# Gated cross-attention block with layer norm and gated tanh feed-forward

A Trainium2 kernel in raw Bass, and a series of changes to it. Each change is traced through the code, then its result is given.

The kernel works through pairs of batch rows in a software pipeline: in turn t one pair's queries and values are projected while attention, the output projection and the feed-forward run for earlier pairs, and each turn has eight units of four heads. Operands of the main products are split into float32r high and low halves; for the activations ACT writes the high half and the vector engine the low one, and SP spreads those of the queries and keys by DMA into `q_parts` and `k_blocks`. Scores go to `ps_s`, the vector engine takes `negs` and the row minimum, ACT does the Exp, gpsimd multiplies by the reciprocal in `weigh`, and the tensor engine transposes the weights and applies them to the values. Three PSUM banks `ps_m` are shared by eight steps per turn, and `bank_of` waits for the reader of the bank's previous contents. Outside the setup, every hand-over between engines is a semaphore whose awaited count is computed from the pair, and for attention also from the unit.

## The inputs

The reference program's inputs, by name, type and shape:

~~~text
x: float32 [128, 128, 256]
ctx_1024: float32 [128, 128, 256]
mask_1x1xSxS2_ik0: int32 [1, 1, 128, 128]
g_xattn: float32 [1]
g_ffn: float32 [1]
L0_xattn_Wv: float32 [256, 256]
L0_xattn_bv: float32 [256]
L0_xattn_Wk: float32 [256, 256]
L0_xattn_bk: float32 [256]
L0_xattn_Wq: float32 [256, 256]
L0_xattn_bq: float32 [256]
L0_xattn_Wo: float32 [256, 256]
L0_xattn_bo: float32 [256]
L0_ffn_weight: float32 [256, 256]
L0_ffn_aux_weight1: float32 [256, 256]
L0_ffn_aux_weight2: float32 [256, 256]
L0_ffn_bias: float32 [256]
~~~

## The kernel

This version passes the check below.

~~~python
from contextlib import ExitStack
import concourse.bass as bass
from concourse import mybir
F32 = mybir.dt.float32
F32R = mybir.dt.float32r
I32 = mybir.dt.int32
ACT = mybir.ActivationFunctionType
ALU = mybir.AluOpType
AX = mybir.AxisListType
P = 128
E = 256
KT = E // P
H = 16
D = E // H
HT = P // D
G = 4
HALF = P // 2
GROUPS = H // G
PAIR = 2
TOK = PAIR * P
UNITS = PAIR * GROUPS
SLOT = 2 * D
EPS = 1e-5
FAR = 2.0 ** 100
def gated_xattn_block(nc, x, ctx, mask, g_xattn, g_ffn, Wv, bv, Wk, bk, Wq, bq, Wo, bo,
                      W1, W2, W3, b_ffn, out):
    N = x.shape[0]
    NP = N // PAIR
    BODY = 4
    x_v = x.rearrange("(p b) s e -> s p b e", b=PAIR)
    ctx_v = ctx.rearrange("(p b) s e -> s p b e", b=PAIR)
    out_v = out.rearrange("(p b) s e -> s p b e", b=PAIR)
    with ExitStack() as stack:
        def sb(name, shape, dt=F32):
            return stack.enter_context(nc.sbuf_tensor(name, shape, dt))
        def psum(name, shape):
            return stack.enter_context(nc.psum_tensor(name, shape, F32))
        def sem(name):
            return stack.enter_context(nc.semaphore(name))
        ident = sb("ident", [P, P])
        mask_i = sb("mask_i", [P, P], I32)
        far = sb("far", [P, P])
        wq_raw, wk_raw, wv_raw = (sb(n, [P, KT, E]) for n in ("wq_raw", "wk_raw", "wv_raw"))
        wq_s, wk_s, wv_s, wo_s, wf_s = (sb(n, [P, 2, KT, E], F32R) for n in ("wq_s", "wk_s", "wv_s", "wo_s", "wf_s"))
        wo_raw, w1_s, w2_s, w3_s = (sb(n, [P, KT, E]) for n in ("wo_raw", "w1_s", "w2_s", "w3_s"))
        wo_g = sb("wo_g", [P, KT, E])
        wq_neg, wk_sorted = sb("wq_neg", [P, KT, E]), sb("wk_sorted", [P, KT, E])
        bqk_raw, bqk_sorted = sb("bqk_raw", [1, 2, E]), sb("bqk_sorted", [1, 2, E])
        bqk = sb("bqk", [P, 2, KT])
        wT_s = sb("wT_s", [P, KT, E])
        w23_s = sb("w23_s", [P, KT, E])
        w123_s = sb("w123_s", [P, KT, E])
        bv_s = sb("bv_s", [P, KT])
        bo_raw = sb("bo_raw", [1, E])
        bv_wide = sb("bv_wide", [P, KT, P])
        bo_g = sb("bo_g", [P, E])
        bf_raw = sb("bf_raw", [1, E])
        bf_low = sb("bf_low", [1, E], F32R)
        bf_rows = sb("bf_rows", [P, E], F32R)
        ones_sq = sb("ones_sq", [P, P], F32R)
        c_zero, c_eps, c_minus_half, c_three_halves = (sb(n, [P, 2 * PAIR]) for n in (
            "c_zero", "c_eps", "c_minus_half", "c_three_halves"))
        ones_row = sb("ones_row", [1, P])
        gates = sb("gates", [P, 2])
        tgates = sb("tgates", [P, 2])
        x_in = [sb(f"x_in{i}", [P, PAIR, E]) for i in range(BODY)]
        ctx_in = [sb(f"ctx_in{i}", [P, PAIR, E]) for i in range(2)]
        xn = sb("xn", [P, PAIR, E])
        xT = sb("xT", [P, 2, KT, TOK], F32R)
        cT = sb("cT", [P, 2, KT, TOK], F32R)
        qT = sb("qT", [P, 2, KT, TOK], F32R)
        kT = sb("kT", [P, 2, KT, TOK], F32R)
        q_parts = [sb(f"q_parts{i}", [P, 2, KT, TOK], F32R) for i in range(2)]
        k_blocks = [sb(f"k_blocks{i}", [P, 2 * KT, HT, TOK], F32R) for i in range(2)]
        v_gap = [sb(f"v_gap{i}", [P, PAIR, H // 2, 3, D]) for i in range(2)]
        y = [sb(f"y{i}", [P, PAIR, E]) for i in range(2)]
        yn = sb("yn", [P, PAIR, E])
        yT = sb("yT", [P, 2, KT, TOK], F32R)
        th = sb("th", [P, PAIR, E])
        res = [sb(f"res{i}", [P, PAIR, E]) for i in range(2)]
        stat6 = sb("stat6", [P, 2, PAIR, 6])
        stat2 = sb("stat2", [P, 2, PAIR, 2])
        ln_t = sb("ln_t", [P, 5, 2 * PAIR])
        negs = [sb(f"negs{i}", [P, G, P]) for i in range(2)]
        neg_max = [sb(f"neg_max{i}", [P, G]) for i in range(2)]
        probs = [sb(f"probs{i}", [P, G, P]) for i in range(4)]
        den = [sb(f"den{i}", [P, G]) for i in range(4)]
        den_r = [sb(f"den_r{i}", [P, G]) for i in range(4)]
        att = [sb(f"att{i}", [P, G, P]) for i in range(2)]
        attT = [sb(f"attT{i}", [P, G, P]) for i in range(2)]
        aT = sb("aT", [P, 2, KT, TOK], F32R)
        ps_s = [psum(f"ps_s{i}", [P, G, P]) for i in range(2)]
        ps_attT = [psum(f"ps_attT{i}", [P, G, P]) for i in range(2)]
        ps_a = psum("ps_a", [P, KT, TOK])
        ps_m = [psum(f"ps_m{i}", [P, 512]) for i in range(3)]
        STEPS = ("v", "cT", "q", "o", "k", "yT", "f", "xT")
        BANK = {name: i % len(ps_m) for i, name in enumerate(STEPS)}
        first_landed = sem("first_landed")
        later_landed = sem("later_landed")
        consts_ready = sem("consts_ready")
        setup_pe = sem("setup_pe")
        setup_act = sem("setup_act")
        setup_dve = sem("setup_dve")
        x_landed = [sem(f"x_landed{i}") for i in range(BODY)]
        ctx_landed = [sem(f"ctx_landed{i}") for i in range(2)]
        q_landed = [sem(f"q_landed{i}") for i in range(2)]
        blocks_landed = [sem(f"blocks_landed{i}") for i in range(2)]
        out_stored = [sem(f"out_stored{i}") for i in range(2)]
        (stat1_ready, xn_ready, xT_done, xT_high, xT_ready, cT_done, cT_high, cT_ready, k_done,
         k_high, k_ready, q_done, q_high, q_ready, v_done, v_ready, s_done, negs_ready, probs_ready,
         den_ready, att_ready, attT_done, attT_by_act, attT_by_dve, pv_done, aT_high, aT_ready,
         o_done, y_ready, stat2_ready, yn_ready, yT_done, yT_high, yT_ready, f_done, th_ready,
         res_ready, dve_step, pool_step, scores_seen, x_biased, bias_landed) = (sem(n) for n in (
             "stat1_ready", "xn_ready", "xT_done", "xT_high", "xT_ready", "cT_done", "cT_high",
             "cT_ready", "k_done", "k_high", "k_ready", "q_done", "q_high", "q_ready", "v_done",
             "v_ready", "s_done", "negs_ready", "probs_ready", "den_ready", "att_ready",
             "attT_done", "attT_by_act", "attT_by_dve", "pv_done", "aT_high", "aT_ready", "o_done",
             "y_ready", "stat2_ready", "yn_ready", "yT_done", "yT_high", "yT_ready", "f_done",
             "th_ready", "res_ready", "dve_step", "pool_step", "scores_seen", "x_biased", "bias_landed"))
        CONSTS = 7
        FIRST, LATER = 16 * 9, 16 * 6
        (SORTED, SETUP_HIGH, SETUP_LOW, SETUP_Q, BIAS_QK, W2_T, W23, W1_T, W123, OUT_BIAS, LATER_HIGH, BF_LOW,
         LATER_LOW) = range(1, 14)
        block = stack.enter_context(nc.Block())
        class Pair:
            def __init__(self, quot, rem):
                self.quot, self.rem = quot + rem // BODY if rem // BODY else quot, rem % BODY
                self.n = self.quot * BODY + self.rem if self.rem else self.quot * BODY
                self.known = isinstance(self.n, int)
            def times(self, per, plus):
                return self.quot * (BODY * per) + (self.rem * per + plus)
            def lap(self, ring, per):
                return self.quot * (BODY // ring * per) + (self.rem // ring + 1) * per
            def back(self, k):
                return Pair(self.quot, self.rem - k)
            def exists(self):
                return not self.known or 0 <= self.n < NP
        def turns(eng, body):
            for t in range(BODY):
                body(Pair(0, t))
            with eng.Fori(1, NP // BODY - 1) as i:
                for r in range(BODY):
                    body(Pair(i, r))
            for t in range(NP - BODY, NP + 3):
                body(Pair(t // BODY, t % BODY))
        def wait(eng, semaphore, value):
            if not isinstance(value, int) or value > 0:
                eng.wait_ge(semaphore, value)
        def unit(b, u):
            return b.back(-(u // UNITS)), u % UNITS
        BY_ACT = (2, 3, 7)
        BY_DVE = tuple(u for u in range(UNITS) if u not in BY_ACT)
        def copied(b, u):
            for semaphore, units in ((attT_by_act, BY_ACT), (attT_by_dve, BY_DVE)):
                if u in units:
                    return semaphore, b.times(len(units), units.index(u) + 1)
        @block.sync
        def _(sp):
            def load_weight(dst, src, landed):
                sp.dma_start(dst[:], src.rearrange("(k p) n -> p k n", p=P)).then_inc(landed, 16)
            def load_first():
                for dst, src in ((wk_raw, Wk), (wv_raw, Wv), (wq_raw, Wq)):
                    load_weight(dst, src, first_landed)
                for i, src in enumerate((bq, bk)):
                    sp.dma_start(bqk_raw[:, i, :], src.rearrange("(a n) -> a n", a=1)).then_inc(first_landed, 16)
                sp.dma_start(bv_s[:], bv.rearrange("(k p) -> p k", p=P), allow_slow_non_contiguous=True).then_inc(first_landed, 16)
                for j, src in enumerate((g_xattn, g_ffn)):
                    sp.dma_start(gates[:, j:j + 1], src.rearrange("(a n) -> a n", a=1).to_broadcast([P, 1])).then_inc(first_landed, 16)
                sp.dma_start(mask_i[:], mask[0, 0]).then_inc(first_landed, 16)
            def load_later():
                for dst, src in ((w2_s, W2), (w3_s, W3), (w1_s, W1), (wo_raw, Wo)):
                    load_weight(dst, src, later_landed)
                for dst, src in ((bo_raw, bo), (bf_raw, b_ffn)):
                    sp.dma_start(dst[:], src.rearrange("(a n) -> a n", a=1)).then_inc(later_landed, 16)
            def early(value, most):
                return value if isinstance(value, int) else sp.snap(value, min_val=0, max_val=most)
            def load_x(p):
                n = early(p.n, NP - 1)
                wait(sp, y_ready, p.times(1, -3))
                sp.dma_start(x_in[p.rem][:], x_v[:, bass.ds(n, 1)].rearrange("s p b e -> s (p b) e")).then_inc(x_landed[p.rem], 16)
            def load_ctx(p):
                n = early(p.n, NP - 1)
                wait(sp, cT_done, p.times(1, -1))
                sp.dma_start(ctx_in[p.rem % 2][:], ctx_v[:, bass.ds(n, 1)].rearrange("s p b e -> s (p b) e")).then_inc(ctx_landed[p.rem % 2], 16)
            def spread(p):
                sp.wait_ge(k_ready, p.times(1, 1))
                for h in range(HT):
                    rows = slice(h * D, (h + 1) * D)
                    sp.dma_start(k_blocks[p.rem % 2][rows, :, h, :].bitcast(F32),
                                 kT[rows, :, :, :].rearrange("d a m n -> d (a m) n").bitcast(F32)).then_inc(blocks_landed[p.rem % 2], 16)
                for h in range(HT):
                    rows, other = slice(h * D, (h + 1) * D), (h + HT // 2) % HT * D
                    sp.dma_start(k_blocks[p.rem % 2][other:other + D, 0:KT, h, :].bitcast(F32),
                                 kT[rows, 0, :, :].bitcast(F32)).then_inc(blocks_landed[p.rem % 2], 16)
            def spread_q(p):
                sp.wait_ge(q_ready, p.times(1, 1))
                for odd in range(2):
                    own, other = slice(odd * HALF, (odd + 1) * HALF), slice((1 - odd) * HALF, (2 - odd) * HALF)
                    for part, rows in ((0, own), (1, other)):
                        sp.dma_start(q_parts[p.rem % 2][rows, odd, :, :].bitcast(F32),
                                     qT[own, part, :, :].bitcast(F32)).then_inc(q_landed[p.rem % 2], 16)
            def store(p):
                n, written = early(p.n, NP - 1), early(p.times(1, 1), NP)
                sp.wait_ge(res_ready, written)
                sp.dma_start(out_v[:, bass.ds(n, 1)].rearrange("s p b e -> s (p b) e"), res[p.rem % 2][:]).then_inc(out_stored[p.rem % 2], 16)
            def body(t):
                if t.known and t.n == 0:
                    load_ctx(t)
                    load_x(t)
                    load_first()
                    load_ctx(t.back(-1))
                    load_x(t.back(-1))
                    load_later()
                    sp.wait_ge(consts_ready, CONSTS)
                    spread(t)
                if t.known and t.n == 1:
                    sp.wait_ge(setup_dve, BF_LOW)
                    sp.dma_start(bf_rows[1:2, :].bitcast(F32), bf_low[:].bitcast(F32)).then_inc(bias_landed, 16)
                if t.back(-2).exists():
                    load_ctx(t.back(-2))
                if t.exists():
                    spread_q(t)
                if t.back(-2).exists():
                    load_x(t.back(-2))
                if t.back(-1).exists():
                    spread(t.back(-1))
                if t.back(3).exists():
                    store(t.back(3))
            turns(sp, body)
            for o in out_stored:
                sp.wait_ge(o, 16 * (NP // 2))
        @block.gpsimd
        def _(pool):
            nc.gpsimd.memset(ident[:], 0.0).then_inc(consts_ready, 1)
            for tile, value in ((c_zero, 0.0), (c_eps, EPS), (c_minus_half, -0.5), (c_three_halves, 1.5)):
                nc.gpsimd.memset(tile[:], value)
            nc.gpsimd.memset(ones_row[:], 1.0)
            nc.gpsimd.memset(ones_sq[:].bitcast(F32), 1.0)
            nc.gpsimd.memset(bf_rows[:].bitcast(F32), 0.0).then_inc(consts_ready, 1)
            pool.wait_ge(consts_ready, 2)
            nc.gpsimd.affine_select(out=ident[:], in_=ident[:], compare_op=ALU.not_equal, fill=1.0, base=0,
                                    pattern=[[-1, P]], channel_multiplier=1).then_inc(consts_ready, 1)
            for i in range(2):
                nc.gpsimd.memset(v_gap[i][:].rearrange("p a b c d -> p (a b c d)"), 0.0).then_inc(consts_ready, 1)
            for i in range(2):
                nc.gpsimd.memset(k_blocks[i][:].rearrange("p a b c -> p (a b c)").bitcast(F32), 0.0).then_inc(consts_ready, 1)
            def rstd_steps(before, first, last):
                vp, r, a, b, nm = (ln_t[:, j, :] for j in range(5))
                moments = stat2[:].rearrange("p a b z -> p (a b) z")
                mean, var = moments[:, :, 0], moments[:, :, 1]
                steps = ((vp, var, c_eps[:], ALU.add), (r, vp, c_minus_half[:], ALU.pow),
                         (a, r, r, ALU.mult), (b, a, vp, ALU.mult), (a, b, c_minus_half[:], ALU.mult),
                         (b, a, c_three_halves[:], ALU.add), (r, r, b, ALU.mult),
                         (a, mean, r, ALU.mult), (nm, c_zero[:], a, ALU.subtract))
                assert len(steps) == RSTD
                for i in range(first, last):
                    nc.gpsimd.tensor_tensor(*steps[i]).then_inc(pool_step, 1)
                    pool.wait_ge(pool_step, before + i + 1)
            def normalise(which, dst, src, ready, i):
                j = which * PAIR + i
                nc.gpsimd.tensor_scalar(dst[:, i, :], src[:, i, :], ln_t[:, 1, j:j + 1], ln_t[:, 4, j:j + 1],
                                        ALU.mult, ALU.add).then_inc(ready, 1)
            RSTD = 9
            def weigh(b, u):
                pool.wait_ge(den_ready, b.times(UNITS, u + 1))
                wait(pool, attT_done, b.times(UNITS, u - 1))
                nc.gpsimd.tensor_tensor(att[u % 2][:], probs[u % 4][:], den_r[u % 4][:].unsqueeze(2).to_broadcast([P, G, P]),
                                        ALU.mult).then_inc(att_ready, 1)
            def body(t):
                nxt, b, c = t.back(-1), t.back(1), t.back(2)
                before = t.times(RSTD, RSTD)
                if t.known and t.n == 0:
                    pool.wait_ge(x_landed[0], 16)
                    pool.wait_ge(stat1_ready, 1)
                    rstd_steps(0, 0, RSTD)
                    for i in range(PAIR):
                        normalise(0, xn, x_in[0], xn_ready, i)
                for u in range(UNITS):
                    if u == 4 and (nxt.exists() or c.exists()):
                        if nxt.exists():
                            wait(pool, xT_done, nxt.times(1, 0))
                            pool.wait_ge(x_landed[nxt.rem], nxt.lap(BODY, 16))
                            pool.wait_ge(stat1_ready, nxt.times(1, 1))
                        if c.exists():
                            wait(pool, yT_done, c.times(1, 0))
                            pool.wait_ge(y_ready, c.times(1, 1))
                            pool.wait_ge(stat2_ready, c.times(1, 1))
                        rstd_steps(before, 0, 5)
                    if u == 5 and (nxt.exists() or c.exists()):
                        rstd_steps(before, 5, RSTD)
                    if u == 1 and b.exists():
                        if b.known and b.n == 0:
                            pool.wait_ge(setup_dve, OUT_BIAS)
                        nc.gpsimd.tensor_tensor(x_in[b.rem][:], x_in[b.rem][:], bo_g[:].unsqueeze(1).to_broadcast([P, PAIR, E]),
                                                ALU.add).then_inc(x_biased, 1)
                    for i in range(PAIR):
                        if u == 7 and c.exists():
                            normalise(1, yn, y[c.rem % 2], yn_ready, i)
                        if u == 6 and nxt.exists():
                            normalise(0, xn, x_in[nxt.rem], xn_ready, i)
                    if unit(b, u + 1)[0].exists():
                        weigh(*unit(b, u + 1))
            turns(pool, body)
        @block.tensor
        def _(pe):
            read_by = {"xT": (xT_ready, -1), "v": (v_ready, 0), "q": (q_ready, 0), "o": (y_ready, 2), "f": (th_ready, 3),
                       "cT": (cT_ready, -1), "yT": (yT_ready, 3), "k": (k_ready, -1)}
            def bank_of(name, t):
                k, turn, bank = STEPS.index(name), t, BANK[name]
                while True:
                    k -= 1
                    if k < 0:
                        k, turn = len(STEPS) - 1, turn.back(1)
                    if turn.known and turn.n < -1:
                        return ps_m[bank]
                    semaphore, lag = read_by[STEPS[k]]
                    if BANK[STEPS[k]] == bank and turn.back(lag).exists():
                        pe.wait_ge(semaphore, turn.back(lag).times(1, 1))
                        return ps_m[bank]
            def transposes(dst, src):
                for k in range(KT):
                    for b in range(PAIR):
                        last = nc.tensor.transpose(dst[:, k * TOK + b * P:k * TOK + (b + 1) * P], src[b][:, k * P:(k + 1) * P], ident[:])
                return last
            PARTS = ((0, 0), (0, 1), (1, 0))
            def project_T(dst, w, src):
                for m in range(KT):
                    terms = [(k, a, b) for k in range(KT) for a, b in PARTS]
                    for n, (k, a, b) in enumerate(terms):
                        last = nc.tensor.matmul(dst[:, m * TOK:(m + 1) * TOK], w[:, a, k, m * P:(m + 1) * P], src[:, b, k, :],
                                                start=(n == 0), stop=(n == len(terms) - 1))
                return last
            def project(dst, src, w, bias=None):
                for i in range(PAIR):
                    o = dst[:, i * E:(i + 1) * E]
                    if bias is not None:
                        nc.tensor.matmul(o, ones_sq[:], bias[:], start=True, stop=False)
                    terms = [(k, a, b) for k in range(KT) for a, b in PARTS]
                    for n, (k, a, b) in enumerate(terms):
                        last = nc.tensor.matmul(o, src[:, a, k, i * P:(i + 1) * P], w[:, b, k, :],
                                                start=(n == 0 and bias is None), stop=(n == len(terms) - 1))
                return last
            def setup(stage):
                turned, product = ps_attT[0][:].rearrange("p a b -> p (a b)"), ps_attT[1][:].rearrange("p a b -> p (a b)")
                def transpose_w(w):
                    for k in range(KT):
                        for j in range(KT):
                            last = nc.tensor.transpose(turned[:, j * E + k * P:j * E + (k + 1) * P], w[:, k, j * P:(j + 1) * P], ident[:])
                    last.then_inc(setup_pe, 1)
                def multiply(rhs):
                    for m in range(KT):
                        for k in range(KT):
                            last = nc.tensor.matmul(product[:, m * E:(m + 1) * E], wT_s[:, k, m * P:(m + 1) * P], rhs[:, k, :],
                                                    start=(k == 0), stop=(k == KT - 1))
                    last.then_inc(setup_pe, 1)
                if stage == 0:
                    pe.wait_ge(later_landed, LATER)
                    transpose_w(w2_s)
                if stage == 1:
                    pe.wait_ge(setup_dve, W2_T)
                    multiply(w3_s)
                if stage == 2:
                    pe.wait_ge(setup_dve, W23)
                    transpose_w(w1_s)
                if stage == 3:
                    pe.wait_ge(setup_dve, W1_T)
                    multiply(w23_s)
                if stage == 4:
                    o = ps_a[:, 0, :]
                    nc.tensor.matmul(o, ones_row[:], bo_raw[:], start=True, stop=False)
                    for k in range(KT):
                        last = nc.tensor.matmul(o, bv_wide[:, k, :], wo_raw[:, k, :], start=False, stop=(k == KT - 1))
                    last.then_inc(setup_pe, 1)
            def scores(b, u):
                n, m, odd = u // GROUPS, u % GROUPS // 2, u % 2
                if u == 0:
                    pe.wait_ge(q_landed[b.rem % 2], b.lap(2, 16 * 4))
                    pe.wait_ge(blocks_landed[b.rem % 2], b.lap(2, 16 * 2 * HT))
                wait(pe, negs_ready, b.times(UNITS, u - 1))
                for part in range(2):
                    last = nc.tensor.matmul(ps_s[u % 2][:], q_parts[b.rem % 2][:, odd, m, n * P:(n + 1) * P],
                                            k_blocks[b.rem % 2][:, part * KT + m, odd * G:(odd + 1) * G, n * P:(n + 1) * P],
                                            start=(part == 0), stop=(part == 1))
                last.then_inc(s_done, 1)
            def transpose_weights(b, u):
                pe.wait_ge(att_ready, b.times(UNITS, u + 1))
                before = unit(b, u - 2)
                if before[0].exists():
                    pe.wait_ge(*copied(*before))
                for j in range(G):
                    last = nc.tensor.transpose(ps_attT[u % 2][:, j, :], att[u % 2][:, j, :], ident[:])
                last.then_inc(attT_done, 1)
            def weigh_values(b, u):
                n, m, odd = u // GROUPS, u % GROUPS // 2, u % 2
                if u == 0:
                    pe.wait_ge(v_ready, b.times(1, 1))
                    wait(pe, aT_ready, b.times(1, 0))
                pe.wait_ge(*copied(b, u))
                for j in range(G):
                    v = v_gap[b.rem % 2][:, n, m * G + j, odd:odd + 2, :].rearrange("p a d -> p (a d)")
                    last = nc.tensor.matmul(ps_a[j * SLOT:(j + 1) * SLOT, m, n * P:(n + 1) * P], v, attT[u % 2][:, j, :],
                                            start=(odd == 0), stop=(odd == 1), tile_position=(0, j * SLOT))
                last.then_inc(pv_done, 1)
            def body(t):
                nxt, b, c, d = t.back(-1), t.back(1), t.back(2), t.back(3)
                def ahead(u):
                    pair, unit_ahead = unit(b, u + 3)
                    if pair.exists():
                        scores(pair, unit_ahead)
                def attend(u):
                    pair, unit_before = unit(b, u - 1)
                    if pair.exists():
                        weigh_values(pair, unit_before)
                    if b.exists():
                        transpose_weights(b, u)
                    if t.known and t.n == 0:
                        setup(u)
                def step(name, pair, ready, count, work, done):
                    if pair.exists():
                        dst = bank_of(name, t)
                        pe.wait_ge(ready, count)
                        work(dst).then_inc(done, 1)
                def pair_of(src):
                    return lambda dst: transposes(dst, [src[:, i, :] for i in range(PAIR)])
                if t.known and t.n == 0:
                    pe.wait_ge(consts_ready, 3)
                    pe.wait_ge(ctx_landed[0], 16)
                    pair_of(ctx_in[0])(ps_m[BANK["cT"]]).then_inc(cT_done, 1)
                    pe.wait_ge(setup_dve, SORTED)
                    for i in range(2):
                        for m in range(KT):
                            last = nc.tensor.matmul(ps_a[:, 0, i * KT + m:i * KT + m + 1], bqk_sorted[:, i, m * P:(m + 1) * P],
                                                    ones_row[:, 0:1], start=True, stop=True)
                    last.then_inc(setup_pe, 1)
                    pe.wait_ge(cT_ready, 1)
                    pe.wait_ge(setup_dve, SETUP_Q)
                    project_T(ps_m[BANK["k"]], wk_s, cT).then_inc(k_done, 1)
                    pe.wait_ge(k_ready, 1)
                    pe.wait_ge(xn_ready, PAIR)
                    pair_of(xn)(ps_m[BANK["xT"]]).then_inc(xT_done, 1)
                ahead(0)
                step("v", t, cT_ready, t.times(1, 1), lambda dst: project(dst, cT, wv_s), v_done)
                attend(0)
                ahead(1)
                step("cT", nxt, ctx_landed[nxt.rem % 2], nxt.lap(2, 16), pair_of(ctx_in[nxt.rem % 2]), cT_done)
                step("q", t, xT_ready, t.times(1, 1), lambda dst: project_T(dst, wq_s, xT), q_done)
                attend(1)
                ahead(2)
                if t.known and t.n == 2:
                    pe.wait_ge(setup_dve, LATER_LOW)
                    pe.wait_ge(bias_landed, 16)
                step("o", c, aT_ready, c.times(1, 1), lambda dst: project(dst, aT, wo_s), o_done)
                attend(2)
                ahead(3)
                step("k", nxt, cT_ready, nxt.times(1, 1), lambda dst: project_T(dst, wk_s, cT), k_done)
                attend(3)
                ahead(4)
                step("yT", d, yn_ready, d.times(PAIR, PAIR), pair_of(yn), yT_done)
                attend(4)
                ahead(5)
                attend(5)
                ahead(6)
                step("f", d, yT_ready, d.times(1, 1), lambda dst: project(dst, yT, wf_s, bf_rows), f_done)
                attend(6)
                ahead(7)
                step("xT", nxt, xn_ready, nxt.times(PAIR, PAIR), pair_of(xn), xT_done)
                attend(7)
            turns(pe, body)
        @block.scalar
        def _(act):
            act.wait_ge(first_landed, FIRST)
            nc.scalar.activation(tgates[:], gates[:], ACT.Tanh).then_inc(setup_act, 1)
            def flat(a):
                return a[:].rearrange("p a b -> p (a b)")
            def high(dst, src, done, count, free, freed, ready, bias=None):
                act.wait_ge(done, count)
                wait(act, free, freed)
                src = src[:] if len(src.shape) == 2 else flat(src)
                if bias is None:
                    last = nc.scalar.activation(dst[:, 0].rearrange("p k n -> p (k n)"), src, ACT.Copy)
                else:
                    for m in range(KT):
                        last = nc.scalar.activation(dst[:, 0, m, :], src[:, m * TOK:(m + 1) * TOK], ACT.Identity, bias=bias[:, m:m + 1])
                last.then_inc(ready, 1)
            def expo(b, u):
                act.wait_ge(negs_ready, b.times(UNITS, u + 1))
                wait(act, att_ready, b.times(UNITS, u - 3))
                for j in range(G):
                    last = nc.scalar.activation(probs[u % 4][:, j, :], negs[u % 2][:, j, :], ACT.Exp, scale=-1.0,
                                                bias=neg_max[u % 2][:, j:j + 1], accum_out=den[u % 4][:, j:j + 1])
                last.then_inc(probs_ready, 1)
            def copy_weights(b, u):
                act.wait_ge(attT_done, b.times(UNITS, u + 1))
                wait(act, pv_done, b.times(UNITS, u - 1))
                nc.scalar.activation(flat(attT[u % 2]), flat(ps_attT[u % 2]), ACT.Copy).then_inc(attT_by_act, 1)
            def high_of_ctx(p):
                high(cT, ps_m[BANK["cT"]], cT_done, p.times(1, 1), v_done, p.times(1, 0), cT_high)
            def high_of_k(p):
                if not p.known or p.n > 0:
                    act.wait_ge(blocks_landed[(p.rem - 1) % 2], p.back(1).lap(2, 16 * 2 * HT))
                high(kT, ps_m[BANK["k"]], k_done, p.times(1, 1), cT_ready, p.times(1, 0), k_high, bqk[:, 1, :])
            def high_of_q(p):
                if not p.known or p.n > 0:
                    act.wait_ge(q_landed[(p.rem - 1) % 2], p.back(1).lap(2, 16 * 4))
                high(qT, ps_m[BANK["q"]], q_done, p.times(1, 1), xT_ready, p.times(1, 0), q_high, bqk[:, 0, :])
            def high_of_x(p):
                high(xT, ps_m[BANK["xT"]], xT_done, p.times(1, 1), q_done, p.times(1, 0), xT_high)
            def body(t):
                nxt, b, c, d = t.back(-1), t.back(1), t.back(2), t.back(3)
                if t.known and t.n == 0:
                    high_of_ctx(t)
                    act.wait_ge(setup_dve, BIAS_QK)
                    high_of_k(t)
                    high_of_x(t)
                for u in range(UNITS):
                    if u == 1 and c.exists():
                        high(aT, ps_a, pv_done, c.times(UNITS, UNITS), o_done, c.times(1, 0), aT_high)
                    if unit(b, u - 1)[0].exists() and (u - 1) % UNITS in BY_ACT:
                        copy_weights(*unit(b, u - 1))
                    if u == 2 and t.exists():
                        high_of_q(t)
                    if u == 7 and d.exists():
                        act.wait_ge(f_done, d.times(1, 1))
                        wait(act, res_ready, d.times(1, 0))
                        nc.scalar.activation(flat(th), ps_m[BANK["f"]][:], ACT.Tanh).then_inc(th_ready, 1)
                    if unit(b, u + 2)[0].exists():
                        expo(*unit(b, u + 2))
                    if u == 0 and t.exists():
                        act.wait_ge(v_done, t.times(1, 1))
                        wait(act, pv_done, t.times(UNITS, -UNITS))
                        nc.scalar.activation(v_gap[t.rem % 2][:, :, :, 0:3:2, :].rearrange("p b a z d -> p (b a) z d"),
                                             ps_m[BANK["v"]][:].rearrange("p (a z d) -> p a z d", z=2, d=D), ACT.Copy).then_inc(v_ready, 1)
                    if u == 1 and nxt.exists():
                        high_of_ctx(nxt)
                    if u == 4 and nxt.exists():
                        high_of_k(nxt)
                    if u == 4 and d.exists():
                        high(yT, ps_m[BANK["yT"]], yT_done, d.times(1, 1), f_done, d.times(1, 0), yT_high)
                    if u == 7 and nxt.exists():
                        high_of_x(nxt)
            turns(act, body)
        @block.vector
        def _(dve):
            def flat(a):
                return a.rearrange("p k n -> p (k n)")
            def setup_first():
                dve.wait_ge(first_landed, FIRST)
                def sort(dst, src, odd):
                    return (dst.rearrange("p k (m z f) -> p (k m) z f", m=KT, z=2)[:, :, odd, :].rearrange("p a (j d) -> p a j d", d=D),
                            src.rearrange("p k (m j z d) -> p (k m) j z d", m=KT, z=2, d=D)[:, :, :, odd, :])
                for odd in range(2):
                    nc.vector.tensor_copy(*sort(bqk_sorted[:, 1:2, :], bqk_raw[:, 1:2, :], odd))
                    last = nc.vector.tensor_scalar(*sort(bqk_sorted[:, 0:1, :], bqk_raw[:, 0:1, :], odd), -float(D) ** -0.5, None, ALU.mult)
                    nc.vector.tensor_copy(*sort(wk_sorted[:], wk_raw[:], odd))
                    last = nc.vector.tensor_scalar(*sort(wq_neg[:], wq_raw[:], odd), -float(D) ** -0.5, None, ALU.mult)
                last.then_inc(setup_dve, 1)
                dve.wait_ge(setup_dve, SORTED)
                nc.vector.tensor_copy(bv_wide[:], bv_s[:].unsqueeze(2).to_broadcast([P, KT, P]))
                for dst, src in ((wk_s, wk_sorted), (wv_s, wv_raw)):
                    last = nc.vector.tensor_copy(flat(dst[:, 0]), flat(src[:]))
                last.then_inc(setup_dve, 1)
                dve.wait_ge(setup_dve, SETUP_HIGH)
                nc.vector.tensor_copy(flat(wq_s[:, 0]), flat(wq_neg[:]))
                for dst, src in ((wk_s, wk_sorted), (wv_s, wv_raw)):
                    last = nc.vector.tensor_tensor(flat(dst[:, 1]), flat(src[:]), flat(dst[:, 0]), ALU.subtract)
                last.then_inc(setup_dve, 1)
                dve.wait_ge(setup_dve, SETUP_LOW)
                nc.vector.tensor_scalar(far[:], mask_i[:], 0, FAR, ALU.is_equal, ALU.mult)
                nc.vector.tensor_tensor(flat(wq_s[:, 1]), flat(wq_neg[:]), flat(wq_s[:, 0]), ALU.subtract).then_inc(setup_dve, 1)
                dve.wait_ge(setup_pe, 1)
                nc.vector.tensor_copy(flat(bqk[:]), ps_a[:, 0, 0:2 * KT]).then_inc(setup_dve, 1)
            def setup_products(stage):
                if stage < 4:
                    dst, src = ((wT_s, ps_attT[0]), (w23_s, ps_attT[1]), (wT_s, ps_attT[0]), (w123_s, ps_attT[1]))[stage]
                    dve.wait_ge(setup_pe, stage + 2)
                    nc.vector.tensor_copy(flat(dst[:]), flat(src[:])).then_inc(setup_dve, 1)
                if stage == 4:
                    dve.wait_ge(setup_act, 1)
                    dve.wait_ge(setup_pe, 6)
                    nc.vector.tensor_scalar(flat(wo_g[:]), flat(wo_raw[:]), tgates[:, 0:1], None, ALU.mult)
                    nc.vector.tensor_scalar(bo_g[:], ps_a[:, 0, :], tgates[:, 0:1], None, ALU.mult).then_inc(setup_dve, 1)
            def setup_later(stage):
                weights = ((wo_s, wo_g), (wf_s, w123_s))
                if stage == 0:
                    dve.wait_ge(setup_dve, OUT_BIAS)
                    nc.vector.tensor_copy(bf_rows[0:1, :], bf_raw[:])
                    for dst, src in weights:
                        last = nc.vector.tensor_copy(flat(dst[:, 0]), flat(src[:]))
                    last.then_inc(setup_dve, 1)
                if stage == 1:
                    dve.wait_ge(setup_dve, LATER_HIGH)
                    nc.vector.tensor_tensor(bf_low[:], bf_raw[:], bf_rows[0:1, :], ALU.subtract).then_inc(setup_dve, 1)
                    for dst, src in weights:
                        last = nc.vector.tensor_tensor(flat(dst[:, 1]), flat(src[:]), flat(dst[:, 0]), ALU.subtract)
                    last.then_inc(setup_dve, 1)
            def maxima(b, u):
                for j in range(G):
                    last = nc.vector.tensor_tensor_reduce(out=negs[u % 2][:, j, :], in0=ps_s[u % 2][:, j, :], in1=far[:], scale=1.0,
                                                          scalar=2 * FAR, op0=ALU.add, op1=ALU.min, accum_out=neg_max[u % 2][:, j:j + 1])
                last.then_inc(negs_ready, 1)
            def reciprocals(b, u):
                dve.wait_ge(probs_ready, b.times(UNITS, u + 1))
                nc.vector.reciprocal(den_r[u % 4][:], den[u % 4][:]).then_inc(den_ready, 1)
            def copy_weights(b, u):
                dve.wait_ge(attT_done, b.times(UNITS, u + 1))
                wait(dve, pv_done, b.times(UNITS, u - 1))
                nc.vector.tensor_copy(flat(attT[u % 2][:]), flat(ps_attT[u % 2][:])).then_inc(attT_by_dve, 1)
            def low(dst, src, high_ready, count, ready, bias=None):
                dve.wait_ge(high_ready, count)
                src = src[:] if len(src.shape) == 2 else flat(src[:])
                if bias is None:
                    last = nc.vector.tensor_tensor(flat(dst[:, 1]), src, flat(dst[:, 0]), ALU.subtract)
                else:
                    for m in range(KT):
                        last = nc.vector.scalar_tensor_tensor(dst[:, 1, m, :], src[:, m * TOK:(m + 1) * TOK], bias[:, m:m + 1],
                                                              dst[:, 0, m, :], ALU.add, ALU.subtract)
                last.then_inc(ready, 1)
            def low_of_ctx(p):
                low(cT, ps_m[BANK["cT"]], cT_high, p.times(1, 1), cT_ready)
            def low_of_k(p):
                wait(dve, s_done, p.times(UNITS, -UNITS))
                low(kT, ps_m[BANK["k"]], k_high, p.times(1, 1), k_ready, bqk[:, 1, :])
            def low_of_x(p):
                low(xT, ps_m[BANK["xT"]], xT_high, p.times(1, 1), xT_ready)
            def stats(which, src):
                for i in range(PAIR):
                    last = nc.vector.bn_stats(stat6[:, which, i, :], src[:, i, :])
                last.then_inc(dve_step, 1)
            def moments(which, ready):
                for i in range(PAIR):
                    last = nc.vector.bn_aggr(stat2[:, which, i, :], stat6[:, which, i, :])
                last.then_inc(ready, 1)
            def stats_of_x(p):
                dve.wait_ge(x_landed[p.rem], p.lap(BODY, 16))
                wait(dve, xn_ready, p.times(PAIR, 0))
                stats(0, x_in[p.rem])
            def body(t):
                nxt, b, c, d = t.back(-1), t.back(1), t.back(2), t.back(3)
                taken = min(t.n + (t.n > 0), NP) + max(0, t.n - 2) if t.known else t.times(2, -1)
                if t.known and t.n == 0:
                    nc.vector.memset(stat2[:].rearrange("p a b c -> p (a b c)"), 1.0)
                    stats_of_x(t)
                    taken = 1
                    dve.wait_ge(dve_step, taken)
                    moments(0, stat1_ready)
                    setup_first()
                    low_of_ctx(t)
                    low_of_k(t)
                    low_of_x(t)
                for u in range(UNITS):
                    x_taken, y_taken = u == 1 and nxt.exists(), u == 4 and c.exists()
                    coming, summed, behind = unit(b, u + 2), unit(b, u + 1), unit(b, u - 1)
                    if coming[0].exists():
                        dve.wait_ge(s_done, coming[0].times(UNITS, coming[1] + 1))
                        dve.sem_inc(scores_seen, 1)
                        maxima(*coming)
                    if x_taken or y_taken:
                        taken = taken + 1
                        dve.wait_ge(dve_step, taken)
                    if summed[0].exists():
                        reciprocals(*summed)
                    if x_taken:
                        moments(0, stat1_ready)
                    if y_taken:
                        moments(1, stat2_ready)
                    if behind[0].exists() and behind[1] in BY_DVE:
                        copy_weights(*behind)
                    if u == 1 and c.exists():
                        low(aT, ps_a, aT_high, c.times(1, 1), aT_ready)
                    if u == 0 and t.exists() and not (t.known and t.n == 0):
                        low_of_x(t)
                    if u == 0 and nxt.exists():
                        stats_of_x(nxt)
                    if u == 2 and t.exists():
                        low(qT, ps_m[BANK["q"]], q_high, t.times(1, 1), q_ready, bqk[:, 0, :])
                    if u == 2 and nxt.exists():
                        low_of_ctx(nxt)
                    if u == 3 and c.exists():
                        dve.wait_ge(x_biased, c.times(1, 1))
                        dve.wait_ge(o_done, c.times(1, 1))
                        nc.vector.tensor_tensor(flat(y[c.rem % 2][:]), ps_m[BANK["o"]][:], flat(x_in[c.rem][:]),
                                                ALU.add).then_inc(y_ready, 1)
                        wait(dve, yn_ready, c.times(PAIR, 0))
                        dve.wait_ge(y_ready, c.times(1, 1))
                        stats(1, y[c.rem % 2])
                    if u == 5 and nxt.exists():
                        low_of_k(nxt)
                    if u == 5 and d.exists():
                        low(yT, ps_m[BANK["yT"]], yT_high, d.times(1, 1), yT_ready)
                    if u == 7 and d.exists():
                        dve.wait_ge(th_ready, d.times(1, 1))
                        wait(dve, out_stored[d.rem % 2], d.lap(2, 16) - 16)
                        nc.vector.scalar_tensor_tensor(flat(res[d.rem % 2][:]), flat(th[:]), tgates[:, 1:2], flat(y[d.rem % 2][:]),
                                                       ALU.mult, ALU.add).then_inc(res_ready, 1)
                    if t.known and t.n == 0:
                        setup_products(u)
                    if t.known and t.n == 1 and u in (3, 4):
                        setup_later(u - 3)
            turns(dve, body)
_INS = ["x", "ctx_1024", "mask_1x1xSxS2_ik0", "g_xattn", "g_ffn", "L0_xattn_Wv", "L0_xattn_bv", "L0_xattn_Wk",
        "L0_xattn_bk", "L0_xattn_Wq", "L0_xattn_bq", "L0_xattn_Wo", "L0_xattn_bo", "L0_ffn_weight",
        "L0_ffn_aux_weight1", "L0_ffn_aux_weight2", "L0_ffn_bias"]
def kernel(**inputs):
    import numpy as np
    import concourse.bacc as bacc
    from concourse.bass_utils import run_bass_kernel_spmd
    nc = bacc.Bacc("TRN2", target_bir_lowering=False, num_devices=1)
    arrays, args = {}, []
    for name in _INS:
        a = np.ascontiguousarray(inputs[name])
        arrays[f"in_{name}"] = a
        args.append(nc.dram_tensor(f"in_{name}", a.shape, mybir.dt.from_np(a.dtype), kind="ExternalInput").ap())
    shape = np.shape(inputs["x"])
    args.append(nc.dram_tensor("out_0", shape, F32, kind="ExternalOutput").ap())
    gated_xattn_block(nc, *args)
    r = run_bass_kernel_spmd(nc, [arrays], core_ids=[0])
    return r.results[0]["out_0"]
~~~

## The check

Each version is built for the chip and then run in the instruction-level simulator with its race detector on. The run must end, and the outputs must be finite and agree with the reference within bounds. A version can fail by a data race (a PSUM bank conflict among them), a semaphore race, a deadlock, NaN or inf, wrong values, a read of memory that it has not written, or a refusal by the build. The simulator fills memory that was never written with NaN and refuses most reads of bytes that still belong to an earlier tile.

## Change 1, to the kernel above

~~~diff
--- before.py
+++ after.py
@@ -472,16 +472,11 @@
             nc.scalar.activation(tgates[:], gates[:], ACT.Tanh).then_inc(setup_act, 1)
             def flat(a):
                 return a[:].rearrange("p a b -> p (a b)")
-            def high(dst, src, done, count, free, freed, ready, bias=None):
+            def high(dst, src, done, count, free, freed, ready):
                 act.wait_ge(done, count)
                 wait(act, free, freed)
                 src = src[:] if len(src.shape) == 2 else flat(src)
-                if bias is None:
-                    last = nc.scalar.activation(dst[:, 0].rearrange("p k n -> p (k n)"), src, ACT.Copy)
-                else:
-                    for m in range(KT):
-                        last = nc.scalar.activation(dst[:, 0, m, :], src[:, m * TOK:(m + 1) * TOK], ACT.Identity, bias=bias[:, m:m + 1])
-                last.then_inc(ready, 1)
+                nc.scalar.activation(dst[:, 0].rearrange("p k n -> p (k n)"), src, ACT.Copy).then_inc(ready, 1)
             def expo(b, u):
                 act.wait_ge(negs_ready, b.times(UNITS, u + 1))
                 wait(act, att_ready, b.times(UNITS, u - 3))
@@ -498,18 +493,17 @@
             def high_of_k(p):
                 if not p.known or p.n > 0:
                     act.wait_ge(blocks_landed[(p.rem - 1) % 2], p.back(1).lap(2, 16 * 2 * HT))
-                high(kT, ps_m[BANK["k"]], k_done, p.times(1, 1), cT_ready, p.times(1, 0), k_high, bqk[:, 1, :])
+                high(kT, ps_m[BANK["k"]], k_done, p.times(1, 1), cT_ready, p.times(1, 0), k_high)
             def high_of_q(p):
                 if not p.known or p.n > 0:
                     act.wait_ge(q_landed[(p.rem - 1) % 2], p.back(1).lap(2, 16 * 4))
-                high(qT, ps_m[BANK["q"]], q_done, p.times(1, 1), xT_ready, p.times(1, 0), q_high, bqk[:, 0, :])
+                high(qT, ps_m[BANK["q"]], q_done, p.times(1, 1), xT_ready, p.times(1, 0), q_high)
             def high_of_x(p):
                 high(xT, ps_m[BANK["xT"]], xT_done, p.times(1, 1), q_done, p.times(1, 0), xT_high)
             def body(t):
                 nxt, b, c, d = t.back(-1), t.back(1), t.back(2), t.back(3)
                 if t.known and t.n == 0:
                     high_of_ctx(t)
-                    act.wait_ge(setup_dve, BIAS_QK)
                     high_of_k(t)
                     high_of_x(t)
                 for u in range(UNITS):
~~~

The ACT engine now writes the high halves of kT and qT without adding bqk and without waiting for BIAS_QK, leaving the bias to low. Two things are to be checked: whether the vector engine's write of bqk is ordered before low_of_k reads it, and whether the low halves stay small enough that the low-by-low product scores leaves out is negligible.

The vector engine writes `bqk` with the last `tensor_copy` of `setup_first` and then issues `low_of_ctx(t)` before `low_of_k(t)`. `low_of_ctx` ends in a `tensor_tensor` that raises `cT_ready`; the tensor engine waits for it before the `k` projection, ACT waits for `k_done`, and `low_of_k` waits for `k_high`. The read of `bqk` thus follows a semaphore path that starts at a vector instruction later than the write. The Trainium skill's page "VectorE: DVE Perf Modes" adds that one intervening vector op already removes a stale scalar read.

A low half is now bias plus rounding residue r, so it is not small. `scores` sums high·high, low·high and high·low; the omitted product expands to bq·bk + rq·bk + bq·rk + rq·rk. The first two carry no key index: they shift all 128 scores of a row equally, and `neg_max` with `den_r` cancels such a shift. The other two keep the residue rk as a factor. Each low half, bias included, is rounded once to float32r as it is written, so the probabilities change only by rounding.

Verdict: it passes the check.

Result: the version passed the check.

## Change 2, to the kernel above

~~~diff
--- before.py
+++ after.py
@@ -509,9 +509,9 @@
                 nxt, b, c, d = t.back(-1), t.back(1), t.back(2), t.back(3)
                 if t.known and t.n == 0:
                     high_of_ctx(t)
+                    high_of_x(t)
                     act.wait_ge(setup_dve, BIAS_QK)
                     high_of_k(t)
-                    high_of_x(t)
                 for u in range(UNITS):
                     if u == 1 and c.exists():
                         high(aT, ps_a, pv_done, c.times(UNITS, UNITS), o_done, c.times(1, 0), aT_high)
@@ -519,6 +519,8 @@
                         copy_weights(*unit(b, u - 1))
                     if u == 2 and t.exists():
                         high_of_q(t)
+                    if u == 4 and nxt.exists():
+                        high_of_k(nxt)
                     if u == 7 and d.exists():
                         act.wait_ge(f_done, d.times(1, 1))
                         wait(act, res_ready, d.times(1, 0))
~~~

The ACT engine calls high_of_x before high_of_k in the first turn, and a call of high_of_k(nxt) is added at u == 4 before expo, beside the existing one. Two things are to be checked: whether the tensor engine can reach the first xT_done before high_of_k has run, and whether k_high rises exactly once per pair, as low_of_k counts it.

In the first turn the tensor engine issues the `k` projection with `.then_inc(k_done, 1)`, then `pe.wait_ge(k_ready, 1)`, and only behind that wait the transposes of `xn` that raise `xT_done`. `k_ready` rises in `low_of_k`, which waits for `k_high` >= 1, and `k_high` rises only in `high_of_k`. ACT now calls `high_of_x(t)` before `high_of_k(t)`, and `high` opens with `act.wait_ge(done, count)`, here `xT_done` >= 1.

The circle closes with all three counts at 0: ACT waits for `xT_done` from the tensor engine, the tensor engine waits for `k_ready` from the vector engine, and the vector engine waits for `k_high`, whose writer stands behind ACT's own wait. No other engine raises any of them.

At u == 4 two calls of `high_of_k(nxt)` each end in `last.then_inc(ready, 1)`. Pair 1 would take `k_high` from 1 to 3, and 3 is the count `low_of_k` awaits for pair 2, so that wait would pass before pair 2's high half exists. This second fault lies inside the unit loop, which ACT never enters.

Verdict: it deadlocks.

Result: the version deadlocked.

~~~text
DeadlockException: Deadlock detected!
simulate(): machine quiescent with 9 timeline(s) still parked — deadlock:
  Core 0: ACT waits for PE, PE waits for DVE, DVE waits for ACT.
  The program has branches, so an instruction said to be still to come may never run.
  Core 0: ACT is stuck at I-4096 (Activation, kernel.py:480): xT_done (Sem120) is 0 and must be >= 1. PE I-1403 (Matmult, kernel.py:323) would add 1, but comes 4 instructions after I-1399, where PE is stuck; 11 more instructions would add to it.
  Core 0: PE is stuck at I-1399 (EventSemaphore, just before kernel.py:323): k_ready (Sem128) is 0 and must be >= 1. DVE I-5326 (TensorScalarPtr, kernel.py:617) would add 1, but comes 1 instruction after I-5325, where DVE is stuck; 11 more instructions would add to it.
[cut]
~~~

## Change 3, to the kernel above

~~~diff
--- before.py
+++ after.py
@@ -110,13 +110,13 @@
          k_high, k_ready, q_done, q_high, q_ready, v_done, v_ready, s_done, negs_ready, probs_ready,
          den_ready, att_ready, attT_done, attT_by_act, attT_by_dve, pv_done, aT_high, aT_ready,
          o_done, y_ready, stat2_ready, yn_ready, yT_done, yT_high, yT_ready, f_done, th_ready,
-         res_ready, dve_step, pool_step, scores_seen, x_biased, bias_landed) = (sem(n) for n in (
+         res_ready, dve_step, pool_step, ln_constants, x_biased, bias_landed) = (sem(n) for n in (
              "stat1_ready", "xn_ready", "xT_done", "xT_high", "xT_ready", "cT_done", "cT_high",
              "cT_ready", "k_done", "k_high", "k_ready", "q_done", "q_high", "q_ready", "v_done",
              "v_ready", "s_done", "negs_ready", "probs_ready", "den_ready", "att_ready",
              "attT_done", "attT_by_act", "attT_by_dve", "pv_done", "aT_high", "aT_ready", "o_done",
              "y_ready", "stat2_ready", "yn_ready", "yT_done", "yT_high", "yT_ready", "f_done",
-             "th_ready", "res_ready", "dve_step", "pool_step", "scores_seen", "x_biased", "bias_landed"))
+             "th_ready", "res_ready", "dve_step", "pool_step", "ln_constants", "x_biased", "bias_landed"))
         CONSTS = 7
         FIRST, LATER = 16 * 9, 16 * 6
         (SORTED, SETUP_HIGH, SETUP_LOW, SETUP_Q, BIAS_QK, W2_T, W23, W1_T, W123, OUT_BIAS, LATER_HIGH, BF_LOW,
@@ -276,6 +276,8 @@
                     for i in range(PAIR):
                         normalise(0, xn, x_in[0], xn_ready, i)
                 for u in range(UNITS):
+                    if b.exists():
+                        weigh(b, u)
                     if u == 4 and (nxt.exists() or c.exists()):
                         if nxt.exists():
                             wait(pool, xT_done, nxt.times(1, 0))
@@ -298,8 +300,6 @@
                             normalise(1, yn, y[c.rem % 2], yn_ready, i)
                         if u == 6 and nxt.exists():
                             normalise(0, xn, x_in[nxt.rem], xn_ready, i)
-                    if unit(b, u + 1)[0].exists():
-                        weigh(*unit(b, u + 1))
             turns(pool, body)
         @block.tensor
         def _(pe):
@@ -519,6 +519,8 @@
                         copy_weights(*unit(b, u - 1))
                     if u == 2 and t.exists():
                         high_of_q(t)
+                    if u == 4 and nxt.exists():
+                        high_of_k(nxt)
                     if u == 7 and d.exists():
                         act.wait_ge(f_done, d.times(1, 1))
                         wait(act, res_ready, d.times(1, 0))
@@ -532,8 +534,6 @@
                                              ps_m[BANK["v"]][:].rearrange("p (a z d) -> p a z d", z=2, d=D), ACT.Copy).then_inc(v_ready, 1)
                     if u == 1 and nxt.exists():
                         high_of_ctx(nxt)
-                    if u == 4 and nxt.exists():
-                        high_of_k(nxt)
                     if u == 4 and d.exists():
                         high(yT, ps_m[BANK["yT"]], yT_done, d.times(1, 1), f_done, d.times(1, 0), yT_high)
                     if u == 7 and nxt.exists():
@@ -598,9 +598,6 @@
                     last = nc.vector.tensor_tensor_reduce(out=negs[u % 2][:, j, :], in0=ps_s[u % 2][:, j, :], in1=far[:], scale=1.0,
                                                           scalar=2 * FAR, op0=ALU.add, op1=ALU.min, accum_out=neg_max[u % 2][:, j:j + 1])
                 last.then_inc(negs_ready, 1)
-            def reciprocals(b, u):
-                dve.wait_ge(probs_ready, b.times(UNITS, u + 1))
-                nc.vector.reciprocal(den_r[u % 4][:], den[u % 4][:]).then_inc(den_ready, 1)
             def copy_weights(b, u):
                 dve.wait_ge(attT_done, b.times(UNITS, u + 1))
                 wait(dve, pv_done, b.times(UNITS, u - 1))
@@ -649,24 +646,25 @@
                     low_of_x(t)
                 for u in range(UNITS):
                     x_taken, y_taken = u == 1 and nxt.exists(), u == 4 and c.exists()
-                    coming, summed, behind = unit(b, u + 2), unit(b, u + 1), unit(b, u - 1)
-                    if coming[0].exists():
-                        dve.wait_ge(s_done, coming[0].times(UNITS, coming[1] + 1))
-                        dve.sem_inc(scores_seen, 1)
-                        maxima(*coming)
                     if x_taken or y_taken:
                         taken = taken + 1
                         dve.wait_ge(dve_step, taken)
-                    if summed[0].exists():
-                        reciprocals(*summed)
+                    coming = unit(b, u + 2)
+                    if coming[0].exists():
+                        dve.wait_ge(s_done, coming[0].times(UNITS, coming[1] + 1))
+                    if b.exists():
+                        dve.wait_ge(probs_ready, b.times(UNITS, u + 1))
+                        nc.vector.reciprocal(den_r[u % 4][:], den[u % 4][:]).then_inc(den_ready, 1)
+                    if coming[0].exists():
+                        maxima(*coming)
+                    if u == 1 and c.exists():
+                        low(aT, ps_a, aT_high, c.times(1, 1), aT_ready)
+                    if unit(b, u - 1)[0].exists() and (u - 1) % UNITS in BY_DVE:
+                        copy_weights(*unit(b, u - 1))
                     if x_taken:
                         moments(0, stat1_ready)
                     if y_taken:
                         moments(1, stat2_ready)
-                    if behind[0].exists() and behind[1] in BY_DVE:
-                        copy_weights(*behind)
-                    if u == 1 and c.exists():
-                        low(aT, ps_a, aT_high, c.times(1, 1), aT_ready)
                     if u == 0 and t.exists() and not (t.known and t.n == 0):
                         low_of_x(t)
                     if u == 0 and nxt.exists():
@@ -683,7 +681,7 @@
                         wait(dve, yn_ready, c.times(PAIR, 0))
                         dve.wait_ge(y_ready, c.times(1, 1))
                         stats(1, y[c.rem % 2])
-                    if u == 5 and nxt.exists():
+                    if u == 4 and nxt.exists():
                         low_of_k(nxt)
                     if u == 5 and d.exists():
                         low(yT, ps_m[BANK["yT"]], yT_high, d.times(1, 1), yT_ready)
~~~

The change moves weigh and the reciprocal to the current unit, puts the reciprocal before maxima, moves high_of_k and low_of_k earlier, and replaces scores_seen with an unused ln_constants. Two things are to be checked: whether maxima overwrites negs and neg_max only after expo has read them, and whether the s_done and k_high counts low_of_k awaits at u == 4 are reachable without later vector work.

At unit u, `maxima(*coming)` serves unit u+2 and writes `negs[u % 2]` and `neg_max[u % 2]`, which `expo` of unit u reads. Ahead of it now stands `dve.wait_ge(probs_ready, b.times(UNITS, u + 1))`, raised by the last Exp of unit u. Where `b` does not exist, in turn 0 at u 6 and 7, `maxima` makes the first writes of both buffers. That `expo` needs the `maxima` issued two units earlier and the `weigh` of unit u-4. Moving `weigh` from one unit's end to the next one's head leaves the gpsimd sequence unchanged.

In turn t, `low_of_k(nxt)` awaits `s_done` >= 8t, completed by `scores(b, 7)` at `ahead(4)`. This needs `negs_ready` through unit 5, from vector unit 3, and `attend(3)`, which needs the reciprocal of unit 3. `k_high` needs the `k` step, behind `cT_ready` from vector unit 2, and ACT's `copy_weights` of unit 3, behind `attend(3)`. Each vector increment in these chains precedes `low_of_k` at u == 4. No line awaits `ln_constants` or the dropped `scores_seen`.

Verdict: it passes the check.

Result: the version passed the check.
